# A change to a kernel

A Trainium2 kernel in raw Bass. Each change is traced through the code before it is run; then its result is given, and at the end why.

## The inputs

From the reference program:

~~~python
kernel_name = 'mk_gnn_resnorm_d1_gnn_r64_f66c49'
_drawn_inputs = setup_inputs
def setup_inputs(seed: int=0):
    np.random.seed(seed)
    _w = jnp.asarray
    def _rec_inputs():
        import jax
        import jax.numpy as jnp
        _gk = jax.random.key(seed)
        x = -0.000202 + 1 * jax.random.normal(jax.random.fold_in(_gk, 1), (100000, 128), jnp.float32)
        src = jax.random.randint(jax.random.fold_in(_gk, 2), (25000,), 0, 100000, jnp.int32)
        dst = jax.random.randint(jax.random.fold_in(_gk, 3), (25000,), 0, 100000, jnp.int32)
        _o = jnp.argsort(dst, stable=True)
        src = src[_o]
        dst = dst[_o]
        return (x, src, dst)
    x, src, dst = _rec_inputs()
    def _L0_gnn_setup():
        import jax, jax.numpy as jnp
        import numpy as np
        N_NODES = 50000
        N_EDGES = 12500
        H = 128
        T = 2
        key = jax.random.key(seed)
        ks = jax.random.split(key, 8)
        s = 0.05
        return {'h': jax.random.normal(ks[0], (N_NODES, H), jnp.float32), 'edges': jax.random.randint(ks[1], (N_EDGES, 2), 0, N_NODES, jnp.int64), 'W_msg': jax.random.normal(ks[2], (T, 2 * H, 2 * H), jnp.float32) * s, 'b_msg': jax.random.normal(ks[3], (T, 2 * H), jnp.float32) * s, 'W_ih': jax.random.normal(ks[4], (T, 3 * H, 2 * H), jnp.float32) * s, 'W_hh': jax.random.normal(ks[5], (T, 3 * H, H), jnp.float32) * s, 'b_ih': jax.random.normal(ks[6], (T, 3 * H), jnp.float32) * s, 'b_hh': jax.random.normal(ks[7], (T, 3 * H), jnp.float32) * s}
    _L0_gnn_all = _L0_gnn_setup()
    _L0_gnn_in = {k: v for k, v in _L0_gnn_all.items() if k in ('W_msg', 'b_msg', 'W_ih', 'W_hh', 'b_ih', 'b_hh')}
    del _L0_gnn_all
    return {'x': x, 'src': src, 'dst': dst, 'L0_gnn_W_msg': _L0_gnn_in['W_msg'], 'L0_gnn_b_msg': _L0_gnn_in['b_msg'], 'L0_gnn_W_ih': _L0_gnn_in['W_ih'], 'L0_gnn_W_hh': _L0_gnn_in['W_hh'], 'L0_gnn_b_ih': _L0_gnn_in['b_ih'], 'L0_gnn_b_hh': _L0_gnn_in['b_hh']}
def setup_inputs(seed=0):
    import zlib
    import numpy as np
    out = dict(_drawn_inputs(seed))
    spreads = {}
    factors = {'L0_gnn_b_msg': 6.613, 'L0_gnn_b_ih': 5.745, 'L0_gnn_b_hh': 8.0}
    for name, (base, spread) in spreads.items():
        noise = np.random.default_rng([zlib.crc32(name.encode()), seed]).standard_normal(out[name].shape)
        drawn = base * np.exp(spread * noise) if base else spread * noise
        out[name] = jnp.asarray(drawn.astype(out[name].dtype))
    for name, factor in factors.items():
        out[name] = (out[name] * factor).astype(out[name].dtype)
    return out
~~~

## The kernel

This version passes the check below. Parts that the changes do not touch are left out, as marked.

~~~python
from contextlib import ExitStack
import concourse.bass as bass
from concourse import mybir
P = 128
TILES = 4
SLOTS = P * TILES
RING = 4
SUB = 8
LN_RING = 8
QUAD = 4
UNIT = 3
UNITS_1 = 24
OUT_LAG = 8
FIRST = 2
SKIP = float(1 << 20)
EPS = 1e-5
ROUND = float(3 << 22)
F32 = mybir.dt.float32
F16 = mybir.dt.float16
BF16 = mybir.dt.bfloat16
I32 = mybir.dt.int32
ALU = mybir.AluOpType
ACT = mybir.ActivationFunctionType
def build(nc, x, src, dst, W_msg, b_msg, W_ih, W_hh, b_ih, b_hh, out):
    N, H = x.shape
    E = src.shape[0]
    assert H == P and W_msg.shape[0] == 2
    NB = -(-E // SLOTS)
    NT = NB * TILES
    EP = NB * SLOTS
    LAST = NB - 1
    FULL, REM = divmod(E, P)
    C1 = NT - P
    assert FULL == NT - 1 and 1 < REM < P - 1 and 0 < C1 < P and N < (1 << 17)
    SUBS = -(-N // (P * SUB))
    TAIL_P = (N - (SUBS - 1) * P * SUB) // SUB
    assert SUBS == 2 * NB and (SUBS - 1) * P * SUB + TAIL_P * SUB == N and 0 < TAIL_P < P
    QUADS = SUBS // QUAD
    assert SUBS - QUADS * QUAD == 2
    ROOT_STEPS = 12
    GUESS = float(0x5f3759df - (1 << 30) - (1 << 22))
    UNITS = -(-NT // UNIT)
    BATCH = 4
    BATCH_BLOCKS = BATCH * UNIT // TILES
    assert BATCH_BLOCKS * TILES == BATCH * UNIT
    UNIT_STEP = [10 + u * 37 // UNITS_1 for u in range(UNITS_1)] + [NB + u for u in range(UNITS - UNITS_1)]
    UNIT_OF = {g: u for u, g in enumerate(UNIT_STEP)}
    assert len(UNIT_OF) == UNITS and UNIT_STEP[UNITS_1 - 1] < NB - 1 and UNIT_STEP[-1] < 2 * NB - 6
    ctx = ExitStack()
    with ctx:
        def sb(name, shape, dt=F32):
            return ctx.enter_context(nc.sbuf_tensor(name, shape, dt))
        def ps(name):
            return ctx.enter_context(nc.psum_tensor(name, [P, SLOTS], F32))
        def sem(name):
            return ctx.enter_context(nc.semaphore(name))
        def sems(name, n):
            return [sem(f"{name}{k}") for k in range(n)]
        table = nc.dram_tensor("h_rows", [2 * EP, P], F32, kind="Internal").ap()
        xd_spill = nc.dram_tensor("xd_spill", [NB, P, SLOTS], F32, kind="Internal").ap()
        rows_d = nc.dram_tensor("rows_d", [3, EP], BF16, kind="Internal").ap()
        deg_d = nc.dram_tensor("deg_d", [1, EP], F32, kind="Internal").ap()
        srcf_d = nc.dram_tensor("srcf_d", [1, EP], F32, kind="Internal").ap()
        h1 = sb("h1", [P, EP])
        srcbuf = [sb(f"srcbuf{k}", [P, SLOTS]) for k in range(RING)]
        dstbuf = [sb(f"dstbuf{k}", [P, SLOTS]) for k in range(RING)]
        aT = [sb(f"aT{k}", [P, SLOTS]) for k in range(2)]
        dhT = [sb(f"dhT{k}", [P, SLOTS]) for k in range(2)]
        hT = [sb(f"hT{k}", [P, SLOTS]) for k in range(2)]
        rn = sb("rn", [P, SLOTS])
        zz = sb("zz", [P, SLOTS])
        dd = sb("dd", [P, SLOTS])
        same = [sb(f"same{k}", [P, SLOTS], BF16) for k in range(2)]
        degl = [sb(f"degl{k}", [6, SLOTS], BF16) for k in range(3)]
        deg_rep = [sb(f"deg_rep{k}", [P, SLOTS]) for k in range(2)]
        rows = sb("rows", [P, SLOTS])
        lnbuf = [sb(f"lnbuf{k}", [P, SUB, P]) for k in range(LN_RING)]
        WA = [sb(f"WA{t}", [P, 3 * P]) for t in range(2)]
        WD = [sb(f"WD{t}", [P, 3 * P]) for t in range(2)]
        WH = [sb(f"WH{t}", [P, 3 * P]) for t in range(2)]
        WB = [sb(f"WB{t}", [6, 3 * P], BF16) for t in range(2)]
        bias = [sb(f"bias{t}", [P, 4]) for t in range(2)]
# ... lines 83 to 102 left out
        psS, psD, psR, psZ, psN, psI, psH, psV = (ps(n) for n in ("psS", "psD", "psR", "psZ", "psN", "psI", "psH", "psV"))
        off = [12 * SLOTS]
        def over_h1(cols, dt=F32):
            a = h1[:, off[0]:off[0] + cols]
            off[0] += cols
            return a if dt is F32 else a.bitcast(dt)
# ... lines 109 to 152 left out
        deg_out = sem("deg_out")
# ... lines 154 to 170 left out
        degl_in = sems("degl_in", 3)
        deg_in = sems("deg_in", 2)
        xd_in = sems("xd_in", RING)
        srcbc_in = sems("srcbc_in", 2)
        src_turned = sem("src_turned")
        dst_turned = sem("dst_turned")
# ... lines 177 to 187 left out
        tanh_done = sem("tanh_done")
        diff_done = sem("diff_done")
        zd_done = sem("zd_done")
        updated = sem("updated")
        back_done = sem("back_done")
        rows_ready = sem("rows_ready")
        rows_out = sem("rows_out")
        ln_in = sems("ln_in", LN_RING)
        ln_out = sems("ln_out", LN_RING)
        ln_bn = sem("ln_bn")
        ln_chain = sem("ln_chain")
        ln_coef = sem("ln_coef")
        ln_done = sem("ln_done")
        above_ready = sem("above_ready")
        found = sem("found")
# ... lines 203 to 210 left out
        f_done = sem("f_done")
        final_out = sems("final_out", RING)
        block = ctx.enter_context(nc.Block())
        def cols(b):
            return slice(b * SLOTS, (b + 1) * SLOTS)
        def tcol(t):
            return slice(t * P, (t + 1) * P)
        def sub_rows(ap, s):
            a = s * P * SUB
            return ap[a:min(N, a + P * SUB), :].rearrange("(p r) f -> p r f", r=SUB)
        def sub_p(s):
            return TAIL_P if s == SUBS - 1 else P
        def unit_tiles(u):
            return range(u * UNIT, min(NT, (u + 1) * UNIT))
        def rank(c):
            return P if c == 0 else C1
        def table_rows(half, b):
            a = half * EP + b * SLOTS
            return table[a:a + SLOTS, :].rearrange("(p t) f -> p (t f)", t=TILES)
        @block.sync
        def _(sp):
            with nc.allow_non_contiguous_dma(reason="the first indices, one per partition"):
                for k, a in enumerate((src, dst)):
                    sp.dma_start(first_idx[:, k, :],
                                 a[0:FIRST * SLOTS].rearrange("(t p) -> p t", p=P)).then_inc(fast_in, 16)
            def whole_rows(k, a, start, t0, t1):
                c, p0, p1 = (0, t0, t1) if t1 <= P else (1, t0 - P, t1 - P)
                sp.dma_start(raw_idx[k][p0:p1, c * P:(c + 1) * P],
                             a[start:start + (t1 - t0) * P].rearrange("(t p) -> t p", p=P)).then_inc(lists_in, 16)
            def part_row(k, a, start, n, t, p0):
                c, t = divmod(t, P)
                sp.dma_start(raw_idx[k][t:t + 1, c * P + p0:c * P + p0 + n],
                             a[start:start + n].rearrange("(a n) -> a n", a=1)).then_inc(lists_in, 16)
            sp.wait_ge(pads_set, 1)
            for k, a, o in ((0, dst, 0), (1, dst, 1), (2, src, 0), (3, dst, -1)):
# ... lines 246 to 251 left out
                part_row(k, a, FULL * P + o, REM - o, FULL, 0)
            def row_load(g):
                b, k, d = g % NB, g % 2, g % 3
                if g >= 2:
                    sp.wait_ge(scan_a, g - 1)
                    if g - 2 < NB:
                        sp.wait_ge(scanned, g - 1)
                sp.dma_start(same[k][:, :], rows_d[0:1, cols(b)].broadcast_to([P, SLOTS])).then_inc(same_in[k], 16)
                if g >= 3:
                    sp.wait_ge(z_done, g - 2)
                for r in (1, 2):
                    sp.dma_start(degl[d][3 * (r - 1):3 * r, :],
                                 rows_d[r:r + 1, cols(b)].broadcast_to([3, SLOTS])).then_inc(degl_in[d], 16)
            def deg_load(b):
                k = b % 2
                if b >= 2:
                    sp.wait_ge(scanned, NB + b - 1)
                sp.dma_start(deg_rep[k][:, :], deg_d[:, cols(b)].broadcast_to([P, SLOTS])).then_inc(deg_in[k], 16)
            def src_load(u):
                k, t = u % 2, unit_tiles(u)
                n = len(t) * P
                if u >= 2:
                    sp.wait_ge(above_ready, u - 1)
                sp.dma_start(src_bc[k][:, 0:n], srcf_d[:, t[0] * P:t[0] * P + n].broadcast_to([P, n]))\
                  .then_inc(srcbc_in[k], 16)
            def ln_load(s):
                k = s % LN_RING
                if s >= LN_RING:
                    sp.wait_ge(ln_out[k], s // LN_RING * 16)
                sp.dma_start(lnbuf[k][0:sub_p(s)], sub_rows(x, s)).then_inc(ln_in[k], 16)
            def ln_store(s):
                k = s % LN_RING
                sp.wait_ge(ln_done, s + 1)
                sp.dma_start(sub_rows(out, s), lnbuf[k][0:sub_p(s)]).then_inc(ln_out[k], 16)
            def spill(b):
                k = b % RING
                sp.wait_ge(src_in[k], (b // RING + 1) * 16 * TILES)
                sp.dma_start(table_rows(1, b), srcbuf[k][:, :]).then_inc(src_spilled[k], 16)
                sp.wait_ge(dst_in[k], (b // RING + 1) * 16 * TILES)
                sp.dma_start(xd_spill[b], dstbuf[k][:, :]).then_inc(dst_spilled[k], 16)
            def rows_store(b):
                sp.wait_ge(rows_ready, b + 1)
                sp.dma_start(table_rows(0, b), rows[:, :]).then_inc(rows_out, 16)
            sp.wait_ge(deg_ready, 1)
            for k, t in enumerate((b_same, b_hi, b_lo)):
                sp.dma_start(rows_d[k, 0:P * P].rearrange("(t p) -> t p", p=P), t[:, 0:P]).then_inc(deg_out, 16)
                sp.dma_start(rows_d[k, P * P:EP].rearrange("(t p) -> t p", p=P),
                             t[0:C1, P:2 * P]).then_inc(deg_out, 16)
            sp.wait_ge(deg_out, 6 * 16)
            row_load(0)
            row_load(1)
            spill(0)
            for s in range(2):
                ln_load(s)
            for f, d, done in ((f_deg, deg_d, deg_out), (f_idx[2], srcf_d, srcf_out)):
                sp.dma_start(d[0, 0:P * P].rearrange("(t p) -> t p", p=P), f[:, 0:P]).then_inc(done, 16)
                sp.dma_start(d[0, P * P:EP].rearrange("(t p) -> t p", p=P), f[0:C1, P:2 * P]).then_inc(done, 16)
            sp.wait_ge(srcf_out, 2 * 16)
            src_load(0)
            src_load(1)
            for b in range(NB + 2):
                if 2 <= b:
                    rows_store(b - 2)
                if b + 2 < NB + 2:
                    row_load(b + 2)
                if b + 1 < NB:
                    spill(b + 1)
                if b < NB and b in UNIT_OF and UNIT_OF[b] + 2 < UNITS:
                    src_load(UNIT_OF[b] + 2)
                if 2 * b + 2 < SUBS:
                    ln_load(2 * b + 2)
                if b >= 2:
                    ln_store(2 * b - 4)
                if 2 * b + 3 < SUBS:
                    ln_load(2 * b + 3)
                if b >= 2:
                    ln_store(2 * b - 3)
                if b == NB - 1:
                    sp.wait_ge(deg_out, 8 * 16)
                    deg_load(0)
                    deg_load(1)
            def xd_load(b):
                k = b % RING
                if b < RING:
                    sp.wait_ge(dst_spilled[k], (LAST - k) // RING * 16 + 16)
                    sp.wait_ge(dst_turned, NB)
                else:
                    sp.wait_ge(y_done, b - RING + 1)
                sp.dma_start(dstbuf[k][:, :], xd_spill[b]).then_inc(xd_in[k], 16)
            xd_load(0)
            xd_load(1)
            for b in range(NB):
                if b + 2 < NB:
                    row_load(NB + b + 2)
                    deg_load(b + 2)
                    xd_load(b + 2)
                u = UNIT_OF.get(NB + b)
                if u is not None and u + 2 < UNITS:
                    src_load(u + 2)
        @block.gpsimd
        def _(pool):
            nc.gpsimd.memset(idw[:, :], 0.0).then_inc(consts, 1)
            pool.wait_ge(consts, 1)
            nc.gpsimd.affine_select(out=ident, in_=ident, compare_op=ALU.not_equal, fill=1.0,
                                    base=0, pattern=[[-1, P]], channel_multiplier=1).then_inc(consts, 1)
            nc.gpsimd.iota(own_i.rearrange("p (b t) -> p b t", t=TILES), pattern=[[SLOTS, NB], [1, TILES]], base=EP,
                           channel_multiplier=TILES).then_inc(own_set, 1)
            def gather(buf, rows_of, index, done):
                for t in range(TILES):
                    nc.gpsimd.indirect_dma_start(
                        out=buf[:, tcol(t)], out_offset=None, in_=rows_of,
                        in_offset=bass.IndirectOffsetOnAxis(ap=index(t), axis=0)).then_inc(done, 16)
            pool.wait_ge(fast_in, 2 * 16)
            for b in range(NB):
                k = b % RING
                if b == FIRST:
                    pool.wait_ge(idx_ready, 1)
                if b >= RING:
                    pool.wait_ge(src_turned, b - RING + 1)
                    pool.wait_ge(src_spilled[k], b // RING * 16)
                I, o = (first_idx, b * TILES) if b < FIRST else (idx, b * TILES)
                gather(srcbuf[k], x, lambda t: I[:, 0, o + t:o + t + 1], src_in[k])
                if b >= RING:
                    pool.wait_ge(dst_turned, b - RING + 1)
                    pool.wait_ge(dst_spilled[k], b // RING * 16)
                gather(dstbuf[k], x, lambda t: I[:, 1, o + t:o + t + 1], dst_in[k])
            def gather_2(b):
                g = NB + b
                k = g % RING
                pool.wait_ge(pos_ready, b // BATCH_BLOCKS + 1)
                pool.wait_ge(src_turned, g - RING + 1)
                if b < RING:
                    pool.wait_ge(src_spilled[k], g // RING * 16)
                gather(srcbuf[k], table, lambda t: pos[:, b * TILES + t:b * TILES + t + 1], src_in[k])
            def scatter(b):
                pool.wait_ge(f_done, b + 1)
                for t in range(TILES):
                    c = b * TILES + t
                    nc.gpsimd.indirect_dma_start(
                        out=out, out_offset=bass.IndirectOffsetOnAxis(ap=idx[:, 2, c:c + 1], axis=0),
                        in_=h1[:, tcol(c)], in_offset=None, bounds_check=N - 1, oob_is_err=False,
                    ).then_inc(final_out[b % RING], 16)
            for k in range(RING):
                pool.wait_ge(src_spilled[k], (LAST - k) // RING * 16 + 16)
            pool.wait_ge(rows_out, NB * 16)
            for b in range(NB):
                gather_2(b)
                if b == OUT_LAG:
                    for k in range(LN_RING):
                        pool.wait_ge(ln_out[k], (SUBS - 1 - k) // LN_RING * 16 + 16)
                if b >= OUT_LAG:
                    scatter(b - OUT_LAG)
            for b in range(NB - OUT_LAG, NB):
                scatter(b)
            for k in range(RING):
                pool.wait_ge(final_out[k], ((LAST - k) // RING + 1) * 16 * TILES)
        @block.tensor
        def _(pe):
            pe.wait_ge(consts, 2)
            def turn_ih(t, c, to):
                for o, g in enumerate((2, 0, 1)):
                    last = nc.tensor.transpose(to[:, o * P:(o + 1) * P], wih_sb[t][:, g, c * P:(c + 1) * P], ident)
                last.then_inc(w_turned, 1)
            def turn_hh(t, to):
                for g in range(3):
                    last = nc.tensor.transpose(to[:, g * P:(g + 1) * P], whh_sb[t][:, g, :], ident)
                last.then_inc(w_turned, 1)
# ... lines 419 to 501 left out
                nc.tensor.matmul(psZ[:, :], WH[t][:, P:2 * P], h, start=False, stop=False)
                nc.tensor.matmul(psZ[:, :], WA[t][:, z_], aT[v][:, :], start=False, stop=False)
                nc.tensor.matmul(psZ[:, :], WD[t][:, z_], dhT[v][:, :], start=False, stop=True).then_inc(z_done, 1)
            def back(g):
                t, b = divmod(g, NB)
                pe.wait_ge(updated, g + 1)
                if t == 0 and b >= 1:
                    pe.wait_ge(rows_ready, b)
                elif t == 1:
                    pe.wait_ge(rows_ready, NB)
                    if b >= 1:
                        pe.wait_ge(y_done, b)
                for k in range(TILES):
                    a = h1[:, tcol(b * TILES + k)] if t == 0 else hT[g % 2][:, tcol(k)]
                    last = nc.tensor.transpose(psH[:, tcol(k)], a, ident)
                last.then_inc(back_done, 1)
            def find_rows(u):
                pe.wait_ge(above_ready, u + 1)
                if u >= 1:
                    pe.wait_ge(signs_done, u)
                    pe.wait_ge(base_done, u)
                else:
                    pe.wait_ge(tables_ready, 1)
                for i in range(len(unit_tiles(u))):
                    n = 0
                    for c in range(2):
# ... lines 528 to 533 left out
            def spare(b):
                if b == 0:
                    pe.wait_ge(w_in[1], 6 * 16)
                    turn_ih(1, 0, psV)
                elif b == 1:
                    pe.wait_ge(w_copied, 4)
                    turn_ih(1, 1, psV)
                elif b == 2:
                    pe.wait_ge(w_copied, 5)
                    turn_hh(1, psV)
                elif b == 3:
                    pe.wait_ge(w_copied, 6)
                    mult_msg(1, 0, psV)
                elif b == 4:
                    pe.wait_ge(w_taken, 4)
                    mult_msg(1, 1, psV)
                elif b == 5:
                    pe.wait_ge(w_taken, 5)
                    mult_bias(1, psV)
                elif b == 6:
                    pe.wait_ge(w_taken, 6)
                    pe.wait_ge(own_set, 2)
                    for c in range(2):
                        last = nc.tensor.matmul(psV[0:rank(c), c:c + 1], own[0:1, c * P:c * P + rank(c)],
                                                ones_f[0:1, 0:1], start=True, stop=True)
                    last.then_inc(base_turned, 1)
                elif b in (7, 8):
                    pe.wait_ge(planes_ready, b - 6)
                    W = 2 * P + 1
                    if b == 7:
                        nc.tensor.matmul(psV[:, 0:W], idw[:, 0:P], planes[:, 0, :], start=True, stop=False)
                        last = nc.tensor.matmul(psV[:, 0:W], neg_id[0:C1, :], planes[0:C1, 1, :], start=False,
                                                stop=True)
                    else:
                        nc.tensor.matmul(psV[0:C1, 0:W], idw[0:C1, 0:C1], planes[0:C1, 1, :], start=True, stop=False)
                        last = nc.tensor.matmul(psV[0:C1, 0:W], idw[:, P:P + C1], planes[:, 0, :], start=False,
                                                stop=True)
                    last.then_inc(shifted, 1)
# ... lines 572 to 595 left out
        def _(act):
# ... lines 597 to 604 left out
            def copy_ih(t, c, from_, n):
                act.wait_ge(w_turned, n)
                nc.scalar.activation(wihT[t][:, c, :], from_[:, 0:3 * P], ACT.Copy).then_inc(w_copied, 1)
            def copy_hh(t, from_, n):
                act.wait_ge(w_turned, n)
                nc.scalar.activation(WH[t][:, :], from_[:, 0:3 * P], ACT.Copy).then_inc(w_copied, 1)
            copy_ih(0, 0, psS, 1)
            copy_ih(0, 1, psD, 2)
            def evac_h(b):
                act.wait_ge(dst_turned, b + 1)
                if b >= 2:
                    act.wait_ge(z_done, b - 1)
                    act.wait_ge(diff_done, b - 1)
                nc.scalar.activation(hT[b % 2][:, :], psD[:, :], ACT.Copy).then_inc(hT_ready, 1)
            def sigmoid_r(g):
                act.wait_ge(r_done, g + 1)
                if g >= 1:
                    act.wait_ge(updated, g)
                nc.scalar.activation(rn[:, :], psR[:, :], ACT.Sigmoid, bias=bias[g // NB][:, 0:1])\
                  .then_inc(r_ready, 1)
            def sigmoid_z(g):
                act.wait_ge(z_done, g + 1)
                if g >= 1:
                    act.wait_ge(zd_done, g)
                nc.scalar.activation(zz[:, :], psZ[:, :], ACT.Sigmoid, bias=bias[g // NB][:, 1:2])\
                  .then_inc(z_ready, 1)
            def tanh(g):
                act.wait_ge(npre_done, g + 1)
                nc.scalar.activation(rn[:, :], rn[:, :], ACT.Tanh, bias=bias[g // NB][:, 2:3]).then_inc(tanh_done, 1)
            def evac_rows(b):
                act.wait_ge(back_done, b + 1)
                if b >= 1:
                    act.wait_ge(rows_out, b * 16)
                nc.scalar.activation(rows[:, :], psH[:, :], ACT.Copy).then_inc(rows_ready, 1)
            def ln_apply(s, r0, r1):
                if not 0 <= s < SUBS:
                    return
                q, n, v = s // QUAD, sub_p(s), s // QUAD % 2
                if r0 == 0:
                    act.wait_ge(ln_coef, q + 1 if q < QUADS else q + 1 + s % QUAD)
                for r in range(r0, r1):
                    c = s % QUAD * SUB + r
                    last = nc.scalar.activation(lnbuf[s % LN_RING][0:n, r, :], lnbuf[s % LN_RING][0:n, r, :],
                                                ACT.Identity, bias=small[v][0:n, 4, c:c + 1],
                                                scale=small[v][0:n, 3, c:c + 1])
                if r1 == SUB:
                    last.then_inc(ln_done, 1)
            def mark_above(u):
                n = len(unit_tiles(u)) * P
                act.wait_ge(srcbc_in[u % 2], (u // 2 + 1) * 16)
                if u >= 1:
                    act.wait_ge(found, u)
                else:
                    act.wait_ge(tables_ready, 1)
                for c in range(2):
                    last = nc.scalar.activation(above[c][0:rank(c), 0:n], src_bc[u % 2][0:rank(c), 0:n], ACT.Sign,
                                                bias=edge_col[0:rank(c), c:c + 1])
                last.then_inc(above_ready, 1)
            def sum_signs(u):
                act.wait_ge(found, u + 1)
                for i, t in enumerate(unit_tiles(u)):
                    V = psV[:, i * (P + 1):i * (P + 1) + P]
# ... lines 667 to 669 left out
            def search(g):
                if g - 1 in UNIT_OF:
                    sum_signs(UNIT_OF[g - 1])
                if g in UNIT_OF:
                    mark_above(UNIT_OF[g])
            def spare(b):
                if b in (1, 2):
                    copy_ih(1, b - 1, psV, b + 3)
                elif b == 3:
                    copy_hh(1, psV, 6)
            evac_h(0)
            copy_hh(0, psR, 3)
            for b in range(NB):
                if b + 1 < NB:
                    evac_h(b + 1)
                spare(b)
                ln_apply(2 * b - 4, 0, 4)
                sigmoid_r(b)
                search(b)
                ln_apply(2 * b - 4, 4, 8)
                ln_apply(2 * b - 3, 0, 2)
                tanh(b)
                ln_apply(2 * b - 3, 2, 6)
                sigmoid_z(b)
                if b >= 1:
                    evac_rows(b - 1)
                ln_apply(2 * b - 3, 6, 8)
            evac_rows(LAST)
            for s in range(2 * NB - 4, SUBS):
                ln_apply(s, 0, SUB)
            def f_apply(b):
                act.wait_ge(f_coef, b // 2 + 1)
                S = f_small[b // 2 % 2]
                for t in range(TILES):
                    c, o = tcol(b * TILES + t), b % 2 * TILES + t
                    last = nc.scalar.activation(h1[:, c], h1[:, c], ACT.Identity, bias=S[:, 4, o:o + 1],
                                                scale=S[:, 3, o:o + 1])
                last.then_inc(f_done, 1)
            for b in range(NB):
                g = NB + b
                search(g)
                sigmoid_r(g)
                if b >= 4:
                    f_apply(b - 4)
                tanh(g)
                sigmoid_z(g)
            for b in range(NB - 4, NB):
                f_apply(b)
        @block.vector
        def _(dve):
            links = [0]
            def link(ins):
                links[0] += 1
                ins.then_inc(prep_v, 1)
                dve.wait_ge(prep_v, links[0])
# ... lines 725 to 756 left out
            for k, a in enumerate((psZ, psN, psI)):
                last = nc.vector.tensor_copy(idx[:, k, :], a[:, 0:NT])
            nc.vector.tensor_scalar(srcq[:, :], psZ[:, 0:NT], 0.25, None, ALU.mult).then_inc(idx_ready, 1)
            dve.wait_ge(w_in[0], 6 * 16)
            dve.wait_ge(w_in[1], 6 * 16)
# ... lines 762 to 781 left out
            def gate_bias(t):
                nc.vector.tensor_tensor(bias[t][:, 0:2], bi_col[t][:, 0:2], bh_col[t][:, 0:2], ALU.add)
                nc.vector.tensor_copy(bias[t][:, 2:3], bi_col[t][:, 2:3])
                return nc.vector.tensor_copy(bias[t][:, 3:4], bh_col[t][:, 2:3])
            def take(to, from_, n):
                dve.wait_ge(w_mult, n)
                return nc.vector.tensor_copy(to, from_).then_inc(w_taken, 1)
            def bias_rows(t, n):
                take(bias_f[0:6, :], psI[0:6, 0:3 * P] if t == 0 else psV[0:6, 0:3 * P], n)
# ... lines 791 to 818 left out
            def scan_dst(b):
                v = b % 2
                dve.wait_ge(hT_ready, b + 1)
                if b >= 1:
                    dve.wait_ge(scanned, b)
                nc.vector.tensor_tensor_scan(dhT[v][:, :], same[v][:, :], psD[:, :],
                                             dhT[1 - v][:, SLOTS - 1:SLOTS] if b >= 1 else 0.0,
                                             ALU.mult, ALU.add).then_inc(scanned, 1)
# ... lines 827 to 832 left out
            def reset_h(g):
                dve.wait_ge(r_ready, g + 1)
                dve.wait_ge(n_done, g + 1)
                nc.vector.scalar_tensor_tensor(out=rn[:, :], in0=psN[:, :], scalar=bias[g // NB][:, 3:4],
                                               in1=rn[:, :], op0=ALU.add, op1=ALU.mult).then_inc(rh_done, 1)
            def add_input(g):
                dve.wait_ge(i_done, g + 1)
                dve.wait_ge(rh_done, g + 1)
                nc.vector.tensor_tensor(rn[:, :], rn[:, :], psI[:, :], ALU.add).then_inc(npre_done, 1)
            def h_minus_n(g):
                t, b = divmod(g, NB)
                dve.wait_ge(tanh_done, g + 1)
                if t == 0:
                    dve.wait_ge(hT_ready, b + 1)
                nc.vector.tensor_tensor(dd[:, :], hT[g % 2][:, :] if t == 0 else h1[:, cols(b)], rn[:, :],
                                        ALU.subtract).then_inc(diff_done, 1)
            def update(g):
                t, b = divmod(g, NB)
                dve.wait_ge(z_ready, g + 1)
                dve.wait_ge(diff_done, g + 1)
                nc.vector.tensor_tensor(dd[:, :], zz[:, :], dd[:, :], ALU.mult).then_inc(zd_done, 1)
                dve.wait_ge(zd_done, g + 1)
                if t == 1:
                    dve.wait_ge(back_done, g - 1)
                nc.vector.tensor_tensor(h1[:, cols(b)] if t == 0 else hT[g % 2][:, :], rn[:, :], dd[:, :],
                                        ALU.add).then_inc(updated, 1)
            def root_step(S, T, c, scale, eps):
                if c == 0:
                    return nc.vector.tensor_scalar(S[:, 1, :], T[:, :, 2], scale * -0.5, eps * -0.5,
                                                   ALU.mult, ALU.add)
                if c == 1:
                    return nc.vector.tensor_scalar(S[:, 0, :].bitcast(I32), S[:, 1, :].bitcast(I32), -0.5, GUESS,
                                                   ALU.mult, ALU.add)
                if c % 3 == 2:
                    return nc.vector.tensor_tensor(S[:, 2, :], S[:, 0, :], S[:, 0, :], ALU.mult)
                if c % 3 == 0:
                    return nc.vector.tensor_tensor(S[:, 2, :], S[:, 2, :], S[:, 1, :], ALU.mult)
                return nc.vector.scalar_tensor_tensor(out=S[:, 0, :], in0=S[:, 2, :], scalar=1.5, in1=S[:, 0, :],
                                                      op0=ALU.add, op1=ALU.mult)
            def root_end(S, T, times):
                nc.vector.tensor_scalar(S[:, 3, :], S[:, 0, :], times, None, ALU.mult)
                return nc.vector.scalar_tensor_tensor(out=S[:, 4, :], in0=T[:, :, 1], scalar=-times, in1=S[:, 0, :],
                                                      op0=ALU.mult, op1=ALU.mult)
            def rows_of(T):
                return T.rearrange("p a (b c) -> p (a b) c", b=2)
            def ln_stats(s, pairs):
                k, n, v = s % LN_RING, sub_p(s), s // QUAD % 2
                if pairs[0] == 0:
                    dve.wait_ge(ln_in[k], (s // LN_RING + 1) * 16)
                for j in pairs:
                    last = nc.vector.bn_stats(st[v][0:n, s % QUAD * (SUB // 2) + j, :],
                                              lnbuf[k][0:n, 2 * j:2 * j + 2, :].rearrange("p r f -> p f r"))
                if pairs[-1] == SUB // 2 - 1:
                    last.then_inc(ln_bn, 1)
            chains = [0]
            def ln_root(q, s0, s1):
                v = q % 2
                n = sub_p(s1 - 1)
                c0, c1 = (s0 - q * QUAD) * SUB, (s1 - q * QUAD) * SUB
                S, T = small[v][0:n, :, c0:c1], rows_of(st[v][0:n, :, :])[:, c0:c1, :]
                dve.wait_ge(ln_bn, s1)
                if q >= 2:
                    dve.wait_ge(ln_done, (q - 1) * QUAD)
                for c in range(ROOT_STEPS - 1):
                    if c:
                        dve.wait_ge(ln_chain, chains[0])
                    root_step(S, T, c, 4.0 / P, EPS).then_inc(ln_chain, 1)
                    chains[0] += 1
                dve.wait_ge(ln_chain, chains[0])
                root_end(S, T, 2.0).then_inc(ln_coef, 1)
            def take_base(u):
                t = unit_tiles(u)
                n = len(t)
                dve.wait_ge(signs_done, u + 1)
                nc.vector.tensor_copy(base[:, t[0]:t[0] + n].rearrange("p (a b) -> p a b", b=1),
# ... lines 908 to 910 left out
            def place(i):
                t0, t1 = i * BATCH * UNIT, min(NT, (i + 1) * BATCH * UNIT)
                n, u1 = t1 - t0, min(UNITS, (i + 1) * BATCH)
                T, F, M, D = (f[:, 0:n] for f in find)
                s, o = signs[:, t0:t1], slice(t0, t1)
                def next_(ins):
                    finds[0] += 1
                    ins.then_inc(find_v, 1)
                    dve.wait_ge(find_v, finds[0])
# ... lines 920 to 928 left out
            def search(g):
                if g - 1 in UNIT_OF:
                    u = UNIT_OF[g - 1]
                    take_base(u)
                    if u % BATCH == BATCH - 1 or u == UNITS - 1:
                        place(u // BATCH)
            def spare(b):
                if b == 4:
                    take(WA[1][:, :], psV[:, 0:3 * P], 4)
                elif b == 5:
                    take(WD[1][:, :], psV[:, 0:3 * P], 5)
                elif b == 6:
                    bias_rows(1, 6).then_inc(w_ready, 1)
                    dve.wait_ge(own_set, 1)
                    nc.vector.tensor_copy(own[:, :], own_i).then_inc(own_set, 1)
                    dve.wait_ge(own_set, 2)
                    nc.vector.tensor_scalar(own_less[:, :], own[:, :], 254.0, None, ALU.subtract)
                    nc.vector.tensor_scalar(pad_up, f_idx[0], 0.0, 2.0 * (N + 1), ALU.is_lt, ALU.mult)
                    link(nc.vector.tensor_scalar(neg_id[0:C1, :], idw[0:C1, C1:C1 + P], -1.0, None, ALU.mult))
                    link(nc.vector.scalar_tensor_tensor(out=code, in0=f_idx[0], scalar=2.0, in1=pad_up, op0=ALU.mult,
                                                        op1=ALU.add))
                    link(nc.vector.tensor_tensor(code, code, f_same, ALU.subtract))
                elif b == 7:
                    link(nc.vector.tensor_scalar(pad_up, code, 1.0 / 512, -255.5 / 512, ALU.mult, ALU.add))
                    dve.wait_ge(base_turned, 1)
                    for c in range(2):
                        n = rank(c)
                        nc.vector.tensor_scalar(planes[0:n, c, P:P + 1], psV[0:n, c:c + 1], float(EP), None,
                                                ALU.subtract)
                        nc.vector.tensor_scalar(edge_col[0:n, c:c + 1], f_idx[0][0:n, c * P:c * P + 1], -1.0, 0.5,
                                                ALU.mult, ALU.add)
                        last = nc.vector.tensor_scalar(planes[0:n, c, 0:P], pad_up[0:n, tcol(c)], ROUND, ROUND,
                                                       ALU.add, ALU.subtract)
                    link(last)
                    nc.vector.memset(edge_col[0:1, 0:1], 1.0)
                    for c in range(2):
                        n = rank(c)
                        last = nc.vector.scalar_tensor_tensor(out=planes[0:n, c, P + 1:2 * P + 1],
                                                              in0=planes[0:n, c, 0:P], scalar=-512.0,
                                                              in1=code[0:n, tcol(c)], op0=ALU.mult, op1=ALU.add)
                    last.then_inc(planes_ready, 1)
                elif b in (8, 9):
                    c = b - 8
                    n = rank(c)
                    D = steps[0:n, c, :]
                    dve.wait_ge(shifted, c + 1)
                    link(nc.vector.tensor_tensor(D, planes[0:n, c, :], psV[0:n, 0:2 * P + 1], ALU.subtract))
                    if c == 0:
                        nc.vector.sem_inc(planes_ready, 1)
                    nc.vector.tensor_scalar(hi_tab[c][0:n, 0:P], D[:, 0:P], 32.0, None, ALU.mult)
                    nc.vector.tensor_scalar(lo_tab[c][0:n, 0:P], D[:, P + 1:2 * P + 1], 1.0 / 16, None, ALU.mult)
                    link(nc.vector.tensor_scalar(hi_tab[c][0:n, P:P + 1], D[:, P:P + 1], 0.5, None, ALU.mult))
                    last = nc.vector.scalar_tensor_tensor(out=lo_tab[c][0:n, P:P + 1], in0=D[:, P:P + 1], scalar=0.5,
                                                          in1=hi_tab[c][0:n, P:P + 1], op0=ALU.mult, op1=ALU.subtract)
                    if c == 1:
                        last.then_inc(tables_ready, 1)
            scan_src(0)
            scan_dst(0)
            for b in range(NB):
                if b >= 1:
                    update(b - 1)
                if b + 1 < NB:
                    scan_src(b + 1)
                    scan_dst(b + 1)
                spare(b)
                search(b)
                ln_stats(2 * b, range(0, 2))
                reset_h(b)
                ln_stats(2 * b, range(2, 4))
                ln_stats(2 * b + 1, range(0, 1))
                add_input(b)
                ln_stats(2 * b + 1, range(1, 3))
                h_minus_n(b)
                ln_stats(2 * b + 1, range(3, 4))
                if b % 2 == 1:
                    ln_root(b // 2, 2 * b - 2, 2 * b + 2)
            update(LAST)
            for s in range(QUADS * QUAD, SUBS):
                ln_root(QUADS, s, s + 1)
            def final_row(b):
                dve.wait_ge(xd_in[b % RING], (b // RING + 1) * 16)
                dve.wait_ge(back_done, NB + b + 1)
                dve.wait_ge(z_done, NB + b + 1)
                nc.vector.tensor_tensor(h1[:, cols(b)], psH[:, :], dstbuf[b % RING][:, :], ALU.add).then_inc(y_done, 1)
            def y_stats(b):
                v = b // 2 % 2
                dve.wait_ge(y_done, b + 1)
                for j in range(2):
                    a = h1[:, b * SLOTS + 2 * j * P:b * SLOTS + 2 * (j + 1) * P].rearrange("p (r f) -> p f r", r=2)
                    nc.vector.bn_stats(f_st[v][:, b % 2 * 2 + j, :], a).then_inc(f_bn, 1)
            def y_root(m, cs, blocks=2):
                v, n = m % 2, blocks * TILES
                S, T = f_small[v][:, :, 0:n], rows_of(f_st[v][:, :, :])[:, 0:n, :]
                for c in cs:
                    if c == 0:
                        dve.wait_ge(f_bn, 4 * m + 2 * blocks)
                        if m >= 2:
                            dve.wait_ge(f_done, 2 * m - 2)
                    else:
                        dve.wait_ge(f_chain, m * (ROOT_STEPS - 1) + c)
                    if c < ROOT_STEPS - 1:
                        root_step(S, T, c, 1.0 / P, EPS).then_inc(f_chain, 1)
                    else:
                        root_end(S, T, 1.0).then_inc(f_coef, 1)
            scan_src(NB)
            times_deg(0)
            for b in range(NB):
# ... lines 1036 to 1040 left out
                    scan_src(g + 1)
                    times_deg(b + 1)
                search(g)
                if b >= 2:
                    final_row(b - 2)
                    y_stats(b - 2)
                reset_h(g)
                if b >= 3 and b % 2 == 1:
                    y_root(m, range(0, 6))
                add_input(g)
                if b >= 3 and b % 2 == 1:
                    y_root(m, range(6, 12))
                h_minus_n(g)
            update(2 * NB - 1)
            for b in range(NB - 2, NB):
                final_row(b)
                y_stats(b)
            y_root((NB - 3) // 2, range(ROOT_STEPS))
            y_root((NB - 1) // 2, range(ROOT_STEPS), 1)
_INS = ["x", "src", "dst", "L0_gnn_W_msg", "L0_gnn_b_msg", "L0_gnn_W_ih", "L0_gnn_W_hh", "L0_gnn_b_ih", "L0_gnn_b_hh"]
def kernel(**inputs):
# ... lines 1062 to 1067 left out
    for name in _INS:
        a = np.ascontiguousarray(inputs[name])
        arrays[f"in_{name}"] = a
        args.append(nc.dram_tensor(f"in_{name}", a.shape, mb.dt.from_np(a.dtype), kind="ExternalInput").ap())
    out = nc.dram_tensor("out_rows", arrays["in_x"].shape, mb.dt.float32, kind="ExternalOutput").ap()
    build(nc, *args, out)
    r = run(nc, [arrays], core_ids=[0])
    return r.results[0]["out_rows"]
~~~

## The check

Each version is built for the chip and then run in the instruction-level simulator with its race detector on. The run must end, and the outputs must be finite and agree with the reference within bounds. A version can fail by a data race, a semaphore race, a deadlock, NaN or inf, wrong values, a read of memory that it has not written, or a refusal by the build. The simulator fills memory that was never written with NaN and refuses most reads of bytes that still belong to an earlier tile.

## Change 1, to the kernel above

~~~diff
--- before.py
+++ after.py
@@ -11,6 +11,7 @@
 UNIT = 3
 UNITS_1 = 24
 OUT_LAG = 8
+MORE = 5
 FIRST = 2
 SKIP = float(1 << 20)
 EPS = 1e-5
@@ -39,6 +40,12 @@
     assert SUBS - QUADS * QUAD == 2
     ROOT_STEPS = 12
     GUESS = float(0x5f3759df - (1 << 30) - (1 << 22))
+    STAT_STEP = [s * (NB + MORE) // SUBS for s in range(SUBS)]
+    APPLY_STEP = [STAT_STEP[min(SUBS - 1, s // QUAD * QUAD + QUAD - 1)] + 1 + s % QUAD // 2 for s in range(SUBS)]
+    STEPS = APPLY_STEP[-1] + 1
+    assert NB < STEPS <= NB + OUT_LAG
+    STATS = [[(s, j) for s in range(SUBS) if STAT_STEP[s] == g for j in range(SUB // 2)] for g in range(2 * NB)]
+    APPLIES = [[(s, r) for s in range(SUBS) if APPLY_STEP[s] == g for r in range(SUB)] for g in range(2 * NB)]
     UNITS = -(-NT // UNIT)
     BATCH = 4
     BATCH_BLOCKS = BATCH * UNIT // TILES
@@ -73,7 +80,7 @@
         same = [sb(f"same{k}", [P, SLOTS], BF16) for k in range(2)]
         degl = [sb(f"degl{k}", [6, SLOTS], BF16) for k in range(3)]
         deg_rep = [sb(f"deg_rep{k}", [P, SLOTS]) for k in range(2)]
-        rows = sb("rows", [P, SLOTS])
+        rows = [sb(f"rows{k}", [P, SLOTS]) for k in range(2)]
         lnbuf = [sb(f"lnbuf{k}", [P, SUB, P]) for k in range(LN_RING)]
         WA = [sb(f"WA{t}", [P, 3 * P]) for t in range(2)]
         WD = [sb(f"WD{t}", [P, 3 * P]) for t in range(2)]
@@ -191,7 +198,7 @@
         updated = sem("updated")
         back_done = sem("back_done")
         rows_ready = sem("rows_ready")
-        rows_out = sem("rows_out")
+        rows_out = sems("rows_out", 2)
         ln_in = sems("ln_in", LN_RING)
         ln_out = sems("ln_out", LN_RING)
         ln_bn = sem("ln_bn")
@@ -291,7 +298,15 @@
                 sp.dma_start(xd_spill[b], dstbuf[k][:, :]).then_inc(dst_spilled[k], 16)
             def rows_store(b):
                 sp.wait_ge(rows_ready, b + 1)
-                sp.dma_start(table_rows(0, b), rows[:, :]).then_inc(rows_out, 16)
+                sp.dma_start(table_rows(0, b), rows[b % 2][:, :]).then_inc(rows_out[b % 2], 16)
+            def stream(g):
+                loads = [s for s in range(SUBS) if STAT_STEP[s] == g + 1]
+                stores = [s for s in range(SUBS) if APPLY_STEP[s] == g]
+                for n in range(max(len(loads), len(stores))):
+                    for s in loads[n:n + 1]:
+                        ln_load(s)
+                    for s in stores[n:n + 1]:
+                        ln_store(s)
             sp.wait_ge(deg_ready, 1)
             for k, t in enumerate((b_same, b_hi, b_lo)):
                 sp.dma_start(rows_d[k, 0:P * P].rearrange("(t p) -> t p", p=P), t[:, 0:P]).then_inc(deg_out, 16)
@@ -301,35 +316,29 @@
             row_load(0)
             row_load(1)
             spill(0)
-            for s in range(2):
-                ln_load(s)
+            for s in range(SUBS):
+                if STAT_STEP[s] == 0:
+                    ln_load(s)
             for f, d, done in ((f_deg, deg_d, deg_out), (f_idx[2], srcf_d, srcf_out)):
                 sp.dma_start(d[0, 0:P * P].rearrange("(t p) -> t p", p=P), f[:, 0:P]).then_inc(done, 16)
                 sp.dma_start(d[0, P * P:EP].rearrange("(t p) -> t p", p=P), f[0:C1, P:2 * P]).then_inc(done, 16)
             sp.wait_ge(srcf_out, 2 * 16)
             src_load(0)
             src_load(1)
-            for b in range(NB + 2):
+            for b in range(NB):
                 if 2 <= b:
                     rows_store(b - 2)
-                if b + 2 < NB + 2:
-                    row_load(b + 2)
+                row_load(b + 2)
                 if b + 1 < NB:
                     spill(b + 1)
-                if b < NB and b in UNIT_OF and UNIT_OF[b] + 2 < UNITS:
+                if b in UNIT_OF and UNIT_OF[b] + 2 < UNITS:
                     src_load(UNIT_OF[b] + 2)
-                if 2 * b + 2 < SUBS:
-                    ln_load(2 * b + 2)
-                if b >= 2:
-                    ln_store(2 * b - 4)
-                if 2 * b + 3 < SUBS:
-                    ln_load(2 * b + 3)
-                if b >= 2:
-                    ln_store(2 * b - 3)
-                if b == NB - 1:
-                    sp.wait_ge(deg_out, 8 * 16)
-                    deg_load(0)
-                    deg_load(1)
+                stream(b)
+            rows_store(NB - 2)
+            rows_store(NB - 1)
+            sp.wait_ge(deg_out, 8 * 16)
+            deg_load(0)
+            deg_load(1)
             def xd_load(b):
                 k = b % RING
                 if b < RING:
@@ -348,6 +357,7 @@
                 u = UNIT_OF.get(NB + b)
                 if u is not None and u + 2 < UNITS:
                     src_load(u + 2)
+                stream(NB + b)
         @block.gpsimd
         def _(pool):
             nc.gpsimd.memset(idw[:, :], 0.0).then_inc(consts, 1)
@@ -393,7 +403,8 @@
                     ).then_inc(final_out[b % RING], 16)
             for k in range(RING):
                 pool.wait_ge(src_spilled[k], (LAST - k) // RING * 16 + 16)
-            pool.wait_ge(rows_out, NB * 16)
+            for k in range(2):
+                pool.wait_ge(rows_out[k], (LAST - k) // 2 * 16 + 16)
             for b in range(NB):
                 gather_2(b)
                 if b == OUT_LAG:
@@ -505,9 +516,10 @@
             def back(g):
                 t, b = divmod(g, NB)
                 pe.wait_ge(updated, g + 1)
-                if t == 0 and b >= 1:
-                    pe.wait_ge(rows_ready, b)
-                elif t == 1:
+                if t == 0:
+                    if b >= 1:
+                        pe.wait_ge(rows_ready, b)
+                else:
                     pe.wait_ge(rows_ready, NB)
                     if b >= 1:
                         pe.wait_ge(y_done, b)
@@ -633,22 +645,20 @@
                 nc.scalar.activation(rn[:, :], rn[:, :], ACT.Tanh, bias=bias[g // NB][:, 2:3]).then_inc(tanh_done, 1)
             def evac_rows(b):
                 act.wait_ge(back_done, b + 1)
-                if b >= 1:
-                    act.wait_ge(rows_out, b * 16)
-                nc.scalar.activation(rows[:, :], psH[:, :], ACT.Copy).then_inc(rows_ready, 1)
-            def ln_apply(s, r0, r1):
-                if not 0 <= s < SUBS:
-                    return
-                q, n, v = s // QUAD, sub_p(s), s // QUAD % 2
-                if r0 == 0:
-                    act.wait_ge(ln_coef, q + 1 if q < QUADS else q + 1 + s % QUAD)
-                for r in range(r0, r1):
+                if b >= 2:
+                    act.wait_ge(rows_out[b % 2], b // 2 * 16)
+                nc.scalar.activation(rows[b % 2][:, :], psH[:, :], ACT.Copy).then_inc(rows_ready, 1)
+            def ln_apply(g, i0, i1):
+                for s, r in APPLIES[g][i0:i1]:
+                    q, n, v = s // QUAD, sub_p(s), s // QUAD % 2
+                    if r == 0:
+                        act.wait_ge(ln_coef, q + 1 if q < QUADS else q + 1 + s % QUAD)
                     c = s % QUAD * SUB + r
                     last = nc.scalar.activation(lnbuf[s % LN_RING][0:n, r, :], lnbuf[s % LN_RING][0:n, r, :],
                                                 ACT.Identity, bias=small[v][0:n, 4, c:c + 1],
                                                 scale=small[v][0:n, 3, c:c + 1])
-                if r1 == SUB:
-                    last.then_inc(ln_done, 1)
+                    if r == SUB - 1:
+                        last.then_inc(ln_done, 1)
             def mark_above(u):
                 n = len(unit_tiles(u)) * P
                 act.wait_ge(srcbc_in[u % 2], (u // 2 + 1) * 16)
@@ -683,20 +693,17 @@
                 if b + 1 < NB:
                     evac_h(b + 1)
                 spare(b)
-                ln_apply(2 * b - 4, 0, 4)
+                ln_apply(b, 0, 4)
                 sigmoid_r(b)
                 search(b)
-                ln_apply(2 * b - 4, 4, 8)
-                ln_apply(2 * b - 3, 0, 2)
+                ln_apply(b, 4, 10)
                 tanh(b)
-                ln_apply(2 * b - 3, 2, 6)
+                ln_apply(b, 10, 14)
                 sigmoid_z(b)
                 if b >= 1:
                     evac_rows(b - 1)
-                ln_apply(2 * b - 3, 6, 8)
+                ln_apply(b, 14, None)
             evac_rows(LAST)
-            for s in range(2 * NB - 4, SUBS):
-                ln_apply(s, 0, SUB)
             def f_apply(b):
                 act.wait_ge(f_coef, b // 2 + 1)
                 S = f_small[b // 2 % 2]
@@ -708,10 +715,13 @@
             for b in range(NB):
                 g = NB + b
                 search(g)
+                ln_apply(g, 0, 4)
                 sigmoid_r(g)
                 if b >= 4:
                     f_apply(b - 4)
+                ln_apply(g, 4, 10)
                 tanh(g)
+                ln_apply(g, 10, None)
                 sigmoid_z(g)
             for b in range(NB - 4, NB):
                 f_apply(b)
@@ -875,15 +885,22 @@
                                                       op0=ALU.mult, op1=ALU.mult)
             def rows_of(T):
                 return T.rearrange("p a (b c) -> p (a b) c", b=2)
-            def ln_stats(s, pairs):
-                k, n, v = s % LN_RING, sub_p(s), s // QUAD % 2
-                if pairs[0] == 0:
-                    dve.wait_ge(ln_in[k], (s // LN_RING + 1) * 16)
-                for j in pairs:
+            def ln_stats(g, i0, i1):
+                for s, j in STATS[g][i0:i1]:
+                    k, n, v = s % LN_RING, sub_p(s), s // QUAD % 2
+                    if j == 0:
+                        dve.wait_ge(ln_in[k], (s // LN_RING + 1) * 16)
                     last = nc.vector.bn_stats(st[v][0:n, s % QUAD * (SUB // 2) + j, :],
                                               lnbuf[k][0:n, 2 * j:2 * j + 2, :].rearrange("p r f -> p f r"))
-                if pairs[-1] == SUB // 2 - 1:
-                    last.then_inc(ln_bn, 1)
+                    if j == SUB // 2 - 1:
+                        last.then_inc(ln_bn, 1)
+            def ln_roots(g):
+                for q in range(QUADS):
+                    if STAT_STEP[q * QUAD + QUAD - 1] == g:
+                        ln_root(q, q * QUAD, q * QUAD + QUAD)
+                if STAT_STEP[SUBS - 1] == g:
+                    for s in range(QUADS * QUAD, SUBS):
+                        ln_root(QUADS, s, s + 1)
             chains = [0]
             def ln_root(q, s0, s1):
                 v = q % 2
@@ -992,19 +1009,15 @@
                     scan_dst(b + 1)
                 spare(b)
                 search(b)
-                ln_stats(2 * b, range(0, 2))
+                ln_stats(b, 0, 2)
                 reset_h(b)
-                ln_stats(2 * b, range(2, 4))
-                ln_stats(2 * b + 1, range(0, 1))
+                ln_stats(b, 2, 5)
                 add_input(b)
-                ln_stats(2 * b + 1, range(1, 3))
+                ln_stats(b, 5, 7)
                 h_minus_n(b)
-                ln_stats(2 * b + 1, range(3, 4))
-                if b % 2 == 1:
-                    ln_root(b // 2, 2 * b - 2, 2 * b + 2)
+                ln_stats(b, 7, None)
+                ln_roots(b)
             update(LAST)
-            for s in range(QUADS * QUAD, SUBS):
-                ln_root(QUADS, s, s + 1)
             def final_row(b):
                 dve.wait_ge(xd_in[b % RING], (b // RING + 1) * 16)
                 dve.wait_ge(back_done, NB + b + 1)
@@ -1044,13 +1057,18 @@
                 if b >= 2:
                     final_row(b - 2)
                     y_stats(b - 2)
+                ln_stats(g, 0, 2)
                 reset_h(g)
+                ln_stats(g, 2, 5)
                 if b >= 3 and b % 2 == 1:
                     y_root(m, range(0, 6))
                 add_input(g)
                 if b >= 3 and b % 2 == 1:
                     y_root(m, range(6, 12))
+                ln_stats(g, 5, 7)
                 h_minus_n(g)
+                ln_stats(g, 7, None)
+                ln_roots(g)
             update(2 * NB - 1)
             for b in range(NB - 2, NB):
                 final_row(b)
~~~

### Trace

1. The diff, hunk by hunk.
   - `MORE = 5`, `STAT_STEP`, `APPLY_STEP`, `STEPS`, `STATS`, `APPLIES`: a step table for the layer-norm (LN) stream.
   - `rows` becomes two [P, 512] buffers, +2 KiB per partition; `rows_out` becomes two semaphores.
   - SP: `rows_store` picks parity; new `stream(g)` replaces the fixed loads and stores; the prologue loads step 0; the loop is cut to NB trips; the last two `rows_store` and `deg_load` follow it; the layer-1 loop gains `stream(NB + b)`.
   - Pool: waits on both `rows_out`.
   - PE: `back` has its conditions regrouped.
   - ACT: `evac_rows` by parity; `ln_apply` takes slices of `APPLIES[g]`, in both layers; the tail loop goes.
   - DVE: `ln_stats` takes slices of `STATS[g]`; `ln_roots(g)` in both layers; the tail roots move.

2. Constants. E = 25000 gives NB = 49, NT = 196, LAST = 48. N = 100000 gives SUBS = 98, TAIL_P = 84, QUADS = 24. `STAT_STEP[s]` = floor(27s/49): s = 0,1 → 0; 2,3 → 1; 4,5 → 2; 95,96 → 52; 97 → 53. `APPLY_STEP`: 0,1 → 2; 2,3 → 3; 92,93 → 53; 94,95 → 52+1+1 = 54; 96,97 → 53+1 = 54. It is monotone. STEPS = 55, and `NB < STEPS <= NB + OUT_LAG` is 49 < 55 <= 57, so the assert holds.

3. Can SP block itself? `ln_load(s)` waits for the store of s-8, which must stand earlier in SP's own order. The load is in stream `STAT_STEP[s]-1`, the store in stream `APPLY_STEP[s-8]`.
   - s%4 = 0: the store is at STAT[s-5]+1; five subs advance 2 or 3 steps, so it is the same stream at worst.
   - s%4 = 1: six subs advance 3 or 4 and only 2 are needed, so the store is strictly earlier.
   - s%4 = 2: the store is at STAT[s-7]+2; seven subs advance 3 or 4, so again the same stream at worst.
   - s%4 = 3: eight subs advance 4 or 5 where 3 are needed, strictly earlier.

4. The ties need index order. A tie for s%4 = 0 needs 27s mod 49 >= 37, and for s%4 = 2 needs >= 42. Then s-1 has remainder at least 10 in the same step, s-2 falls in the step before and s+1 in the next, so `loads` is [s-1, s]. The tying store s-8 heads its pair. Another pair cannot share that stream: second halves land one step after first halves, and quads are at least two steps apart. Thus the order is load s-1, store s-8, load s. Example s = 96: stream 51 has loads [95, 96] and stores [88, 89]; store 88 precedes load 96. Load s-1 is of a strict class. No self-block.

5. Do the loads and stores cover all subs? The prologue takes step 0, streams 0..52 load steps 1..53, and stores end in stream 54 with [94, 95, 96, 97]. Streams run to 97. Each `ln_in[k]` has one load in flight, since load s waits for the store of s-8; `(s // LN_RING + 1) * 16` still counts.

6. DVE statistics. Slices [0,2], [2,5], [5,7], [7,None] cover a list of 4 or 8 entries, and the load wait stands at j == 0. `ln_roots` follows the whole list, so a sub of the next quad may already have raised `ln_bn` past s1; its increments all come from DVE in order, and the lower threshold still implies the needed ones. Could `bn_stats` overwrite `st[v]` before a root reads it? Quad q+2 begins at STAT[4q+8], at least two steps after root q at STAT[4q+3]. VectorE's queue is strict FIFO by the Trainium skill's TensorE page, and waits on DVE's own later results (`zd_done`, `scanned`) fall between.

7. `small[v]` reuse: root q waits `ln_done >= (q - 1) * QUAD`. For q = 24 that is 92, quad 22's last apply, in ACT step STAT[91]+2 = 52, while the root is in DVE step 53. Reachable. The last quad gives `ln_coef` 25 and 26, matching `q + 1 + s % QUAD`.

8. ACT slices: layer 0 covers [0,4,10,14,None], layer 1 [0,4,10,None]; step 54 has 32 entries, all in the final slices. Increment at r == 7 in s order, so `ln_store`'s `s + 1` is right. The in-place write of `lnbuf` follows DVE's reads through `ln_bn` and `ln_coef`; reload follows `ln_out`.

9. Does a cycle cross engines? ACT step g applies need roots from DVE step g-1 or earlier. SP stream g needs ACT step g. DVE step g+1 statistics need stream g. DVE step g waits for `tanh_done` of ACT step g, which needs only DVE step g results issued earlier. In layer 1, SP step b first issues `row_load(NB + b + 2)` and `deg_load(b + 2)`, used by DVE in step b+1; `xd_load(b + 2)` waits `y_done` b-1, from DVE step b; `src_load` waits `mark_above` at the start of ACT's step. Then `stream(NB + b)` waits ACT's same step. All edges lead forward.

10. `rows`. `evac_rows(b)` waits `rows_out[b % 2] >= b // 2 * 16`: b = 2 needs store 0, b = 3 store 1, b = 48 needs 24 even stores, 0..46. Store 46 is issued in SP step 48 before `stream(48)`. Store 45, needed by `evac_rows(47)` in ACT step 48, is issued in SP step 47. `rows_store(b)` waits `rows_ready` b+1. Pool's thresholds are 25*16 (evens 0..48) and 24*16 (odds 1..47). Each semaphore has one store in flight, as the DMA page of the Trainium skill advises.

11. The removed single-buffer wait is replaced by the parity wait. Is `psH` still guarded? `back` in layer 0 waits `rows_ready` b; layer 1 waits `rows_ready` NB. The regrouped branches have the same truth table.

12. `deg_load(0)` now follows `rows_store(48)`, which needs `evac_rows(LAST)`, hence `update(LAST)`. DVE issues `update(LAST)` before `times_deg(0)`, so the wait resolves.

13. Pool at b == 8 waits for every `ln_out`, the thirteenth store on slots 0 and 1. Those finish after step 54 = NB+5. Gathers 0..8 (blocks 49..57) are issued before that wait, while step 54 shows a need for block 55 (`scan_src(g + 1)`). Any PE lookahead to 57 is still supplied. Scatters to `out` come after the wait, so LN stores cannot overwrite them.

14. Space: printed tensors total about 187.5 KiB with the extra `rows`, but lines 83 to 102 are left out and no total can be formed; growth is 2 KiB. Whether `st`, `small`, `f_st` and `f_small` are separate is also there. `st` and `small` could hardly lie over `h1`, since LN previously ran while all of `h1` was filled. Operands and engines are otherwise unchanged.

15. Weighing. No printed line yields a fault. The riskiest new access is `ln_load(s)` in a stream that also holds the store of s-8; the loop `for n in range(max(len(loads), len(stores)))` puts that store one position earlier in every tie. The remaining risk is unseen allocation. The forecast is a pass.

Verdict before the run: it passes the check (chance of passing: 88 in 100).

### Result

The version passed the check. It also gave the right result on a Trainium2 chip.

## Why change 1 passed

A near version deadlocked:

~~~text
DeadlockException: Deadlock detected!
simulate(): machine quiescent with 5 timeline(s) still parked — deadlock:
  Core 0: PL is stuck at I-3125 (EventSemaphore, just after kernel.py:371): ln_out0 (Sem186) is 192 and must be >= 208. Everything found on this core that adds to it has run; SP I-1129 (DMACopy, kernel.py:292) is the last in program order.
  Core 0: ACT is stuck at I-10862 (EventSemaphore, just before kernel.py:635): r_done (Sem162) is 57 and must be >= 58. PE I-7058 (Matmult, kernel.py:501) would add 1, but comes 9 instructions after I-7045, where PE is stuck; 40 more instructions would add to it.
[cut]
~~~

From that version to this one:

~~~diff
--- before.py
+++ after.py
@@ -303,5 +303,5 @@
                 loads = [s for s in range(SUBS) if STAT_STEP[s] == g + 1]
                 stores = [s for s in range(SUBS) if APPLY_STEP[s] == g]
-                for n in range(2):
+                for n in range(max(len(loads), len(stores))):
                     for s in loads[n:n + 1]:
                         ln_load(s)
@@ -703,5 +703,5 @@
                 if b >= 1:
                     evac_rows(b - 1)
-                ln_apply(b, 14, 2 * SUB)
+                ln_apply(b, 14, None)
             evac_rows(LAST)
             def f_apply(b):
@@ -722,5 +722,5 @@
                 ln_apply(g, 4, 10)
                 tanh(g)
-                ln_apply(g, 10, 2 * SUB)
+                ln_apply(g, 10, None)
                 sigmoid_z(g)
             for b in range(NB - 4, NB):
@@ -1016,5 +1016,5 @@
                 ln_stats(b, 5, 7)
                 h_minus_n(b)
-                ln_stats(b, 7, SUB)
+                ln_stats(b, 7, None)
                 ln_roots(b)
             update(LAST)
@@ -1068,5 +1068,5 @@
                 ln_stats(g, 5, 7)
                 h_minus_n(g)
-                ln_stats(g, 7, SUB)
+                ln_stats(g, 7, None)
                 ln_roots(g)
             update(2 * NB - 1)
~~~

The easiest place to break was step 54. `APPLY_STEP` clamps the last short quad with `min(SUBS - 1, ...)`, so subs 94 and 95 (52+1+1) and subs 96 and 97 (53+1+0) all land there: four stores and 32 apply entries, where other steps hold at most two subs.

`for n in range(max(len(loads), len(stores)))` issues all four stores, and `ln_apply(g, 10, None)` takes entries 10 to 31, so `ln_done` can reach 98.

The near version stopped at `range(2)` and at `2 * SUB` = 16. In step 54 it applied and stored 94 and 95 only; 96 and 97 were loaded and their statistics taken, but they were never applied or stored. Slot 0 holds subs 0, 8, ..., 96, thirteen in all; without 96 it got 12 × 16 = 192. Pool's wait before the first `scatter` wants (97 - 0) // 8 * 16 + 16 = 208, exactly the message: `ln_out0` "is 192 and must be >= 208", with every increment found already run. The likely chain, partly through unprinted lines: Pool issues no later gather, PE starves, and ACT waits for `r_done` 58.

The deciding rule comes from code and message: every increment that a wait counts must be issued. Load s still follows store s-8 in SP's order, as at s = 96: load 95, store 88, load 96.

The trace in hindsight. The forecast was right. Step 5 decided it: stores "end in stream 54 with [94, 95, 96, 97]", with step 13 giving the thirteenth store on slots 0 and 1.

Step 4 is false in "quads are at least two steps apart": quad 23 starts applying at 53 and quad 24 at 54. The tie argument survives, since stream 54 has no loads. Step 8 is false in "all in the final slices": in step 54 entries 0 to 9 go to the first two slices and 22 of the 32 to the last.

Steps 12 and 13 leaned on unprinted PE order and lookahead, and step 14 on unseen allocation; the pass settles these for the simulator, and the chip run gave the right result too.

To carry over. When a fixed two-per-step stream becomes a table of steps, count the entries of the last, clamped step and check that every loop bound and slice covers them, against the total that the final semaphore wait expects.
